# A change to a kernel

A Trainium2 kernel in raw Bass. Each change is traced through the code before it is run; then its result is given, and at the end why.

## The inputs

The reference program's inputs, by name, type and shape:

~~~text
L0_attn_a_x: float32 [16, 256, 128]
L0_attn_a_A_log: float32 [4, 64]
L0_attn_a_Dp: float32 [4, 128]
L0_attn_a_W_in: float32 [4, 512, 128]
L0_attn_a_b_in: float32 [4, 512]
L0_attn_a_W_xp: float32 [4, 64, 256]
L0_attn_a_b_xp: float32 [4, 64]
L0_attn_a_W_dt: float32 [4, 128, 256]
L0_attn_a_b_dt: float32 [4, 128]
L0_attn_a_W_out: float32 [4, 128, 256]
L0_attn_a_b_out: float32 [4, 128]
L0_attn_a_W_qkv: float32 [4, 384, 128]
L0_attn_a_b_qkv: float32 [4, 384]
L0_attn_a_W_ao: float32 [4, 128, 128]
L0_attn_a_b_ao: float32 [4, 128]
L0_attn_a_g1: float32 [4, 128]
L0_attn_a_be1: float32 [4, 128]
L0_attn_a_g2: float32 [4, 128]
L0_attn_a_be2: float32 [4, 128]
L0_attn_a_W_f1: float32 [4, 512, 128]
L0_attn_a_b_f1: float32 [4, 512]
L0_attn_a_W_f2: float32 [4, 128, 512]
L0_attn_a_b_f2: float32 [4, 128]
L0_attn_b_Wq: float32 [128, 128]
L0_attn_b_bq: float32 [128]
L0_attn_b_Wk: float32 [128, 128]
L0_attn_b_bk: float32 [128]
L0_attn_b_Wv: float32 [128, 128]
L0_attn_b_bv: float32 [128]
L0_attn_b_Wo: float32 [128, 128]
L0_attn_b_bo: float32 [128]
L0_attn_b_sample_idx: int32 [35]
L0_ffn_router_w: float32 [128, 16]
L0_ffn_expert_bias: float32 [16]
L0_ffn_shared_w1: float32 [1, 128, 512]
L0_ffn_shared_w2: float32 [1, 128, 512]
L0_ffn_shared_w3: float32 [1, 512, 128]
L0_ffn_routed_w1: float32 [16, 128, 128]
L0_ffn_routed_w2: float32 [16, 128, 128]
L0_ffn_routed_w3: float32 [16, 128, 128]
~~~

## The kernel

This version passes the check below. Parts that the changes do not touch are left out, as marked.

~~~python
from contextlib import ExitStack
import concourse.bass as bass
from concourse import mybir
F32 = mybir.dt.float32
F32R = mybir.dt.float32r
I32 = mybir.dt.int32
ALU = mybir.AluOpType
ACT = mybir.ActivationFunctionType
AX = mybir.AxisListType
ds = bass.ds
P = 128
BATCH, SEQ, D = 16, 256, 128
# ... lines 13 to 15 left out
LAYERS, STATES, HEADS, DH = 4, 64, 16, 8
# ... lines 17 to 25 left out
GROUPS = 4
# ... lines 27 to 43 left out
def build_program(nc, x_d, mw_d, xp_d, tw_d, w12_d, gw_d, idx_d, out_d):
    ctx = ExitStack()
    with ctx:
        def sem(name):
            return ctx.enter_context(nc.semaphore(name))
        base = (nc.sbuf_base + 63) // 64 * 64
        top = [base]
        def at(name, shape, dt=F32, where=None):
            where = top if where is None else where
            n = 4
            for s in shape[1:]:
                n *= s
            t = nc.alloc_sbuf_tensor_at(name, shape, dt, offset=where[0])
            where[0] += (n + 63) // 64 * 64
            return t
        streams = at("streams", [P, 2 * TOK])
        xa = streams[:, 0:TOK]
        res = streams[:, TOK:2 * TOK]
        mw = at("mw", [P, MCOLS])
        tw = at("tw", [P, TCOLS])
        wxp = at("wxp", [P, 2, 2, P])
        w1h = at("w1h", [P, BLOCKS, D], F32R)
        w1l = at("w1l", [P, BLOCKS, D], F32R)
        w2h = at("w2h", [P, BLOCKS, D], F32R)
        w2l = at("w2l", [P, BLOCKS, D], F32R)
        gw = at("gw", [P, GCOLS])
        ident = at("ident", [P, P])
        center = at("center", [P, P])
        average = at("average", [P, P])
# ... lines 73 to 79 stand in the diff
            a, m = MW[name]
            return mw[:, a + k:a + k + (m if n is None else n)]
        def T(name, k=0, n=None):
            a, m = TW[name]
            return tw[:, a + k:a + k + (m if n is None else n)]
        def G(name, k=0, n=None):
            a, m = GW[name]
            return gw[:, a + k:a + k + (m if n is None else n)]
        w = [work + (3 * 16 + 3 * 4 + 3 * 4) * 1024]
        sq = at("sq", [P, 2, CH], where=w)
        logv = at("logv", [P, 2, CH], where=w)
        rstd = at("rstd", [P, 2, CH], where=w)
        unit = at("unit", [P, 2, CH], where=w)
        w = [work]
        xi = at("xi", [P, 2, TOK], where=w)
# ... lines 95 to 110 left out
        assert w[0] <= end
# ... lines 112 to 140 left out
        before = at("before", [P, ntile], where=w)
        w3h = at("w3h", [P, BLOCKS * D], F32R, where=w)
        w3l = at("w3l", [P, BLOCKS * D], F32R, where=w)
        assert w[0] <= end
# ... lines 145 to 158 left out
        maskb = at("maskb", [P, SEQ], where=w)
        selo = at("selo", [P, SEQ], where=w)
        vmean = at("vmean", [P, 3], where=w)
        xsum = at("xsum", [P, 3], where=w)
        assert w[0] <= end, (w[0], end)
        w = [work]
        hqk = [at(f"hqk{r}", [P, 2, 4, SEQ], F32R, where=w) for r in range(4)]
        hvx = [at(f"hvx{r}", [P, 2, 4, 4, 32], where=w) for r in range(4)]
        hxs = at("hxs", [P, SEQ], where=w)
        hqk32 = at("hqk32", [P, 2, SEQ], where=w)
        hqks = at("hqks", [P, 3, 2, SEQ], F32R, where=w)
        hpt = at("hpt", [P, 4, 4, 2, SEQ], where=w)
        assert w[0] >= work + 88 * 1024
        hmt = at("hmt", [32, SEQ], F32R, where=w)
        hmx = at("hmx", [P, 4, 2, HEADS], where=w)
# ... lines 174 to 179 stand in the diff
        w = [work + (3 * 16 + 3 * 4 + 3 * 4) * 1024]
        idx_i = at("idx_i", [P, SAMPLES], I32, where=w)
        idx_f = at("idx_f", [P, SAMPLES], where=w)
        idx_n = at("idx_n", [P, SAMPLES], where=w)
        idx_c = at("idx_c", [P, SAMPLES], I32, where=w)
        xg = at("xg", [P, BATCH, SC], where=w)
        ksg = at("ksg", [P, BATCH, SC], where=w)
        headmask = at("headmask", [P, HEADS], where=w)
        kbd = at("kbd", [P, 2, HEADS, SC], where=w)
        qf = at("qf", [P, 2, SEQ], where=w)
        mxq = at("mxq", [P, 2, 2, HEADS], where=w)
        mall = at("mall", [P, 2, BATCH, HEADS], where=w)
        mrow = at("mrow", [P, 2, SEQ], where=w)
        mwork = at("mwork", [P, 2, SEQ], where=w)
        mtop = at("mtop", [P, 2, 8], where=w)
# ... lines 195 to 198 left out
        ps = ctx.enter_context(nc.psum_tensor("ps", [P, 8, CH], F32))
# ... lines 200 to 203 left out
        def counter(name, n=1):
            s = sem(name)
            counted[s.name] = (s, n)
            return s
# ... lines 208 to 231 left out
        waited = sem("waited")
# ... lines 233 to 270 left out
        m3_skip = counter("m3_skip")
# ... lines 272 to 313 left out
        hd_q = counter("hd_q", 2)
        hd_hi = counter("hd_hi")
        hd_parts = counter("hd_parts")
        hd_spill = counter("hd_spill", 64)
        hd_scat = counter("hd_scat", 64)
        hd_am = counter("hd_am", 16)
        hd_max = counter("hd_max", 16)
        hd_mhi = counter("hd_mhi")
        hd_mlo = counter("hd_mlo")
        hd_tp = counter("hd_tp")
        hd_mt = counter("hd_mt")
        hd_mx = counter("hd_mx", 32)
        hd_sc = counter("hd_sc", 8)
        hd_exp = counter("hd_exp", 8)
        hd_vp = counter("hd_vp")
# ... lines 329 to 335 stand in the diff
        hd_aop = counter("hd_aop")
        hd_ao = counter("hd_ao")
        hd_bp = counter("hd_bp")
        hd_bo = counter("hd_bo")
        at_xm = counter("at_xm")
        at_vmp = counter("at_vmp")
        at_vm = counter("at_vm")
        at_sel = counter("at_sel")
        at_mask = counter("at_mask", 16)
        b_kbd = counter("b_kbd")
        b_q = counter("b_q")
        b_qf = counter("b_qf")
        b_s = counter("b_s", 2)
        b_mx = counter("b_mx", 2)
        b_m = counter("b_m", 2)
        def nth(s, c, k=0):
            n = counted[s.name][1]
            return n * c + (n * CREDIT + k + 1)
        def every(s, c):
            n = counted[s.name][1]
            return n * c + n * (CREDIT + 1)
# ... lines 357 to 368 left out
        def sequences(eng, step, last):
            step(0, 0, 0, first=True)
            with eng.Fori(0, 4) as i:
                for k in range(3):
                    step(i * 3 + (1 + k), i + (1 + k) // 3, (1 + k) % 3)
            step(13, 4, 1)
            step(14, 4, 2, proj=False)
            step(15, 5, 0, nxt=False, proj=False)
            last()
        def heads(eng, step, last):
            step(0, 0, first=True)
            with eng.Fori(0, 3) as i:
                for k in range(4):
                    step(i * 4 + (1 + k), (1 + k) % 4)
            step(13, 1, n3=False)
            step(14, 2, n2=False, n3=False)
            step(15, 3, n1=False, n2=False, n3=False)
            last()
# ... lines 387 to 390 left out
        def _(sp):
            for c in range(NC):
                sp.dma_start(res[:, c * CH:(c + 1) * CH], x_d[:, c * CH:(c + 1) * CH]).then_inc(load_x[c], 16)
            for s, n in counted.values():
                sp.sem_inc(s, CREDIT * n)
# ... lines 396 to 412 left out
            def attention(e, probsparse):
# ... lines 414 to 419 left out
                def spill_qk(b, third, r, first=False):
                    B = e * BATCH + b
                    if not first:
# ... lines 423 to 426 left out
                def spread_qk(b, r):
                    B = e * BATCH + b
                    sp.wait_ge(at_spill, every(at_spill, B))
# ... lines 430 to 441 left out
                def step(b, third, r, nxt=True, proj=True, first=False):
# ... lines 443 to 446 left out
                    if probsparse and not first:
# ... lines 448 to 452 left out
                for b in (0, 1):
                    spill_qk(b, 0, b, first=b == 0)
                    spread_qk(b, b)
                send_max(0, 0, 0)
                sequences(sp, step, (lambda: send_mask(15)) if probsparse else (lambda: None))
            def head_attention(l):
                def spill(b):
                    B = l * BATCH + b
                    sp.wait_ge(hd_parts, nth(hd_parts, B))
                    sp.wait_ge(hd_scat, every(hd_scat, B - 1))
                    rows = hqk_d.rearrange("g d t a j n -> j (g d) (t a) n")
                    for j in range(4):
                        sp.dma_start(rows[j], hqks[32 * j:32 * j + 32].bitcast(F32).rearrange("p t a n -> p (t a) n"))\
                          .then_inc(hd_spill, 16)
                def scatter(b, r):
                    B = l * BATCH + b
                    sp.wait_ge(hd_spill, every(hd_spill, B))
                    sp.wait_ge(hd_sc, nth(hd_sc, B - 4, 7))
                    rows = hqk_d.rearrange("g d t a j n -> g (d t) a j n")
                    for g in range(GROUPS):
                        sp.dma_start(hqk[r][32 * g:32 * g + 24].bitcast(F32), rows[g]).then_inc(hd_scat, 16)
                def send_max(b, r):
                    B = l * BATCH + b
                    sp.wait_ge(hd_mt, nth(hd_mt, B))
# ... lines 477 to 483 stand in the diff
                        send_max(b + 1, (r + 1) % 4)
                    if n3:
                        scatter(b + 3, (r + 3) % 4)
                for b in range(3):
# ... lines 488 to 494 stand in the diff
                load_layer(l + 1)
                sp.wait_ge(pool_step, cleared(l))
                sp.sem_inc(waited, 1)
                head_attention(l)
                sp.wait_ge(hd_ao, every(hd_ao, l * BATCH + (BATCH - 1)))
                sp.sem_inc(waited, 1)
                load_attention(l + 1)
                sp.wait_ge(f_out, every(f_out, l * NC + (NC - 1)))
                sp.sem_inc(waited, 1)
                load_network(l + 1)
            passed(sp, LN_B)
            sp.dma_start(idx_i[:], idx_d).then_inc(load_i, 16)
            sp.wait_ge(mask_ready, 1)
            for h in range(2):
                sp.dma_start(mask_d.rearrange("(g r d) n -> g r d n", g=2, d=DH)[h],
# ... lines 510 to 520 left out
        def _(pe):
            mm = nc.tensor.matmul
            def norm(n, src, ready=None, hooks=None):
                def quad(q):
# ... lines 525 to 530 left out
                    def variance(k):
# ... lines 532 to 535 left out
                        if hooks and (q, k) in hooks:
                            hooks[q, k]()
# ... lines 538 to 544 left out
                if hooks:
# ... lines 546 to 550 left out
            def m1(l):
                with pe.Fori(0, NC // 2) as i:
                    for u in range(2):
                        C = l * NC + i * 2 + u
                        if u == 0:
                            pe.wait_ge(f_out, every(f_out, l * NC - 1))
# ... lines 557 to 564 left out
            def m2(l):
                with pe.Fori(0, NC // 2) as i:
                    for u in range(2):
                        C = l * NC + i * 2 + u
                        if u == 0:
                            pe.wait_ge(m1_evac, every(m1_evac, l * NC + (NC - 1)))
# ... lines 571 to 591 left out
            def m3(l):
                with pe.Fori(0, NC // 4) as i:
# ... lines 594 to 609 left out
                    pe.wait_ge(m2_uin, every(m2_uin, l * NC + (NC - 1)))
# ... lines 611 to 651 left out
            def attention(e, probsparse, part="middle"):
# ... lines 653 to 683 left out
                def scores(b, p, r):
                    B = e * BATCH + b
                    if p % 4 == 0:
                        pe.wait_ge(at_mx[p // 4], every(at_mx[p // 4], B))
# ... lines 688 to 726 left out
                def step(b, third, r, nxt=True, proj=True, first=False):
                    B = e * BATCH + b
                    t, rn = third + (r + 1) // 3, (r + 1) % 3
                    for p in range(8):
# ... lines 731 to 740 left out
                        if p == 1:
                            if not first:
# ... lines 743 to 746 left out
                        if p == 2:
                            values(b, 0, r)
                            if not first:
                                pe.wait_ge(at_ml, nth(at_ml, B, 1))
                                to_rows(b - 1, 0)
                        if p == 3 and not first:
                            to_rows(b - 1, 1)
                        if p == 4:
                            values(b, 1, r)
                            if proj:
                                if first:
# ... lines 758 to 768 left out
                        if p == 6:
                            values(b, 2, r)
                            if not first:
# ... lines 772 to 776 left out
                        if p == 7 and not first:
# ... lines 778 to 783 left out
                if part == "end":
# ... lines 785 to 793 left out
                sequences(pe, step, last)
            def head_attention(l, part="middle"):
# ... lines 796 to 819 left out
                def values(b, j, r):
                    B = l * BATCH + b
                    pe.wait_ge(hd_exp, nth(hd_exp, B, 2 * j + 1))
                    if j == 0:
                        pe.wait_ge(hd_raw, nth(hd_raw, B - 1))
                        pe.wait_ge(hd_v, nth(hd_v, B))
                    for kt in range(2):
                        for g in range(GROUPS):
                            last = mm(ps[32 * g:32 * g + 32, 6, (j // 2) * SEQ:(j // 2 + 1) * SEQ],
                                      hvx[r][:, kt, g, j, :], hpt[:, j, g, kt, :],
                                      start=j % 2 + kt == 0, stop=j % 2 + kt == 2)
                    last.then_inc(hd_pv, 1)
                def maxima(b):
                    pe.wait_ge(hd_mlo, nth(hd_mlo, l * BATCH + b))
                    for qt in range(2):
# ... lines 835 to 844 stand in the diff
                        last = mm(ps[:, 7, 0:SEQ], T("wo", x * D, D), hon[:, x, :], start=x == 0, stop=x == 1)
                    last.then_inc(hd_aop, 1)
                def value_bias():
                    for x in range(2):
                        last = mm(ps[:, 7, 0:1], T("wo", x * D, D), T("bv", x, 1), start=x == 0, stop=x == 1)
                    last.then_inc(hd_bp, 1)
                def step(b, r, first=False, n1=True, n2=True, n3=True):
                    B = l * BATCH + b
                    for p in range(8):
                        if p == 0:
                            pe.wait_ge(hd_mx, every(hd_mx, B))
                        if p == 4 and n2:
                            pe.wait_ge(hd_scat, every(hd_scat, B + 2))
                        ahead, o, ra = (1, 8 + 2 * p, (r + 1) % 4) if p < 4 else (2, 2 * p - 8, (r + 2) % 4)
                        both = n1 if p < 4 else n2
# ... lines 860 to 862 left out
                                pe.wait_ge(hd_max, nth(hd_max, B + ahead, o + u - 2))
                                row(o + u, ra, 0)
                            score(2 * p + u, r, 0)
                            if both:
                                row(o + u, ra, 1).then_inc(hd_am, 1)
                            last = score(2 * p + u, r, 1)
                        last.then_inc(hd_sc, 1)
                        if p == 0 and n1:
                            pe.wait_ge(hd_mt, nth(hd_mt, B))
                            pe.wait_ge(hd_ao, nth(hd_ao, B - 2))
                            project_v(b + 1)
                        if p == 1 and not first:
                            values(b - 1, 3, (r + 3) % 4)
                        if p == 2 and n3:
                            pe.wait_ge(hd_v, nth(hd_v, B + 1))
# ... lines 878 to 898 stand in the diff
                        if p == 7 and not first:
# ... lines 900 to 906 stand in the diff
                def first_qk():
                    pe.wait_ge(m3_res, every(m3_res, l * NC + (NC - 1)))
                    pe.wait_ge(ln_aff, nth(ln_aff, l * (2 * NC)))
                    project_qk(0)
                def first_v():
                    pe.wait_ge(hd_q, nth(hd_q, l * BATCH, 1))
                    project_v(0)
                def second_qk():
                    pe.wait_ge(hd_v, nth(hd_v, l * BATCH))
                    project_qk(1)
                def third_qk():
# ... lines 918 to 933 stand in the diff
                    if o == 8:
                        pe.wait_ge(hd_q, nth(hd_q, l * BATCH + 2, 1))
                        value_bias()
                    rows(0, o, 0)
                pe.wait_ge(hd_scat, every(hd_scat, l * BATCH + 1))
                for o in range(8):
                    if o == 2:
                        pe.wait_ge(hd_bo, nth(hd_bo, l))
                        maxima(0)
                    rows(1, o, 1)
                heads(pe, step, last)
            def all_of(steps):
                for step in steps:
                    step()
            def router(n, c):
                def step():
# ... lines 950 to 955 left out
                return step
# ... lines 957 to 1000 left out
            def choose():
# ... lines 1002 to 1023 left out
                pe.wait_ge(b_m, every(b_m, BATCH - 1))
# ... lines 1025 to 1029 left out
            gate(pe, SETUP)
            norm(0, res, ready=lambda c: pe.wait_ge(load_x[c], 16), hooks={"apart": None})
            gate(pe, LN0)
            gate(pe, SPLIT)
            with pe.Fori(0, LAYERS) as l:
                pe.wait_ge(load_m, l * 48 + 48)
                pe.sem_inc(waited, 1)
                m1(l)
                m2(l)
                m3(l)
                pe.wait_ge(load_t, l * 16 + 16)
                begin = head_attention(l, "begin")
                norm(l * 2 + 1, xa, ready=lambda c: pe.wait_ge(m3_res, nth(m3_res, l * NC + c)),
                     hooks={(0, 2): begin[0], (1, 0): begin[1], (1, 2): begin[2], (1, 3): begin[3]})
                pe.wait_ge(ln_unit, every(ln_unit, l * (2 * NC) + (2 * NC - 1)))
# ... lines 1045 to 1051 stand in the diff
            gate(pe, STAGE_A)
            pe.wait_ge(load_g, 32)
            norm(9, res, ready=lambda c: pe.wait_ge(add_res, nth(add_res, c)), hooks=routers(9))
            router(9, NC - 2)()
            router(9, NC - 1)()
            gates(0)
            experts(0)
            gate(pe, EXP_F1)
            norm(10, res)
            gate(pe, LN_B)
            pe.wait_ge(load_t, (LAYERS + 1) * 16)
            choose()
            gate(pe, CHOOSE)
            all_of(attention(0, True, "begin"))
            attention(0, True)
            last = attention(0, True, "end")
            norm(11, res, ready=lambda c: pe.wait_ge(at_ao, nth(at_ao, c * 2 + 1)),
                 hooks={**routers(11), (0, 0): last[0], (0, 1): last[1], (0, 2): last[2], (0, 3): last[3],
# ... lines 1070 to 1076 left out
        def _(act):
            A = nc.scalar.activation
            def norm(n, hooks=None):
                def quad(q):
                    def square(k):
# ... lines 1082 to 1084 left out
                        A(sq[:, k % 2, :], ps[:, k, :], ACT.Square).then_inc(ln_sq, 1)
                    square(0)
                    square(1)
                    for k in range(4):
# ... lines 1089 to 1091 left out
                        A(logv[:, k % 2, :], ps[:, 4 + k % 2, :], ACT.Ln, bias=acol[:, 3:4]).then_inc(ln_log, 1)
# ... lines 1093 to 1096 left out
                        A(rstd[:, k % 2, :], logv[:, k % 2, :], ACT.Exp, scale=-0.5).then_inc(ln_rstd, 1)
                        if hooks and (q, k) in hooks:
                            hooks[q, k]()
                if hooks:
# ... lines 1101 to 1105 left out
            def m1(l):
                act.preload_act_table(ACT.Silu)
                with act.Fori(0, NC // 2) as i:
                    for u in range(2):
                        C = l * NC + i * 2 + u
                        for o in range(4):
# ... lines 1112 to 1115 left out
                            A(dst, ps[:, 4 * u + o, :], ACT.Silu, bias=M("b_in", o, 1)).then_inc(m1_evac, 1)
            def m2(l):
                A(acol[:, 0:1], M("A_log"), ACT.Exp).then_inc(acol_exp, 1)
                act.wait_ge(acol_neg, l + CREDIT + 1)
                act.sem_inc(waited, 1)
                with act.Fori(0, NC // 2) as i:
                    for u in range(2):
# ... lines 1123 to 1125 left out
                        A(absd[:, u, :], ps[:, u, :], ACT.Abs, bias=M("b_dt")).then_inc(m2_abs, 1)
                        act.wait_ge(m2_abs, nth(m2_abs, C))
                        A(absd[:, u, :], absd[:, u, :], ACT.Exp, scale=-1.0).then_inc(m2_exp, 1)
                        act.wait_ge(m2_exp, nth(m2_exp, C))
                        act.wait_ge(m2_delta, nth(m2_delta, C - 2))
                        A(logd[:, u, :], absd[:, u, :], ACT.Ln, bias=1.0).then_inc(m2_log, 1)
                    for u in range(2):
# ... lines 1133 to 1135 left out
                        A(adisc[:, u, :], ps[:, 2 + u, 0:SEQ], ACT.Exp, scale=acol[:, 1:2]).then_inc(m2_adisc, 1)
            def m3(l):
                A(acol[:, 2:3], M("Dp"), ACT.Identity, bias=1.0).then_inc(acol_skip, 1)
                act.wait_ge(acol_skip, l + CREDIT + 1)
                act.sem_inc(waited, 1)
                with act.Fori(0, NC // 2) as i:
                    for u in range(2):
                        act.wait_ge(m3_res, nth(m3_res, l * NC + i * 2 + u - 2))
                        A(xd[:, u, :], xa[:, ds((i * 2 + u) * CH, CH)], ACT.Identity, scale=acol[:, 2:3],
                          bias=M("b_out")).then_inc(m3_skip, 1)
            def f(l):
                act.preload_act_table(ACT.Gelu)
                with act.Fori(0, NC // 2) as i:
                    for u in range(2):
                        C = l * NC + i * 2 + u
                        for o in range(4):
# ... lines 1152 to 1154 left out
                            A(hid[:, o // 2, o % 2, :], ps[:, o, :], ACT.Gelu, bias=M("b_f1", o, 1)).then_inc(f_g, 1)
            def attention(e, probsparse, part="middle"):
                def high(b):
                    B = e * BATCH + b
                    act.wait_ge(at_proj, nth(at_proj, B, 0))
                    act.wait_ge(at_spill, every(at_spill, B - 1))
                    for dst, bias, at_ in ((qks[:, 0, 0:2, :], "bq", 0), (qks[:, 1, 0:3:2, :], "bk", SEQ)):
                        A(dst, ps[:, 7, at_:at_ + SEQ].unsqueeze(1).broadcast_to([P, 2, SEQ]), ACT.Identity,
                          bias=T(bias)).then_inc(at_hi, 1)
                def minus_max(b, half):
                    B = e * BATCH + b
                    act.wait_ge(at_tp, nth(at_tp, B, half))
                    act.wait_ge(at_mx[half], every(at_mx[half], B - 1))
                    A(mh[:, half, :], ps[0:8, 7, 0:SEQ], ACT.Identity, scale=-1.0).then_inc(at_mh, 1)
                def exps(b, p):
# ... lines 1170 to 1173 left out
                    A(pt[:, j % 2, 2 * (p % 2):2 * (p % 2) + 2, :, :],
                      ps[:, 2 + 2 * (p % 2):4 + 2 * (p % 2), :], ACT.Exp, scale=QSCALE).then_inc(at_exp, 1)
                def evac(b, j):
# ... lines 1177 to 1179 left out
                    A(oraw[:, j, :], ps[:, 6, (j % 2) * SEQ:(j % 2 + 1) * SEQ], ACT.Copy).then_inc(at_oev, 1)
                def columns(b, r):
                    B = e * BATCH + b
                    act.wait_ge(at_aop, nth(at_aop, B - 1))
                    if probsparse:
                        act.wait_ge(at_sel, nth(at_sel, b))
                        A(onT[:], selo[:], ACT.Identity, bias=vmean[:, r:r + 1]).then_inc(at_ob, 1)
                    else:
                        act.wait_ge(at_obp, nth(at_obp, B))
                        A(onT[:], ps[:, 7, 0:SEQ], ACT.Copy).then_inc(at_ob, 1)
                def step(b, third, r, nxt=True, proj=True, first=False):
                    for p in range(8):
                        if p == 7 and not first:
                            columns(b - 1, (r + 2) % 3)
# ... lines 1194 to 1196 left out
                        if p == 1:
                            if not first:
# ... lines 1199 to 1206 left out
                if part == "end":
                    return [lambda: columns(15, 0)]
# ... lines 1209 to 1211 left out
                sequences(act, step, last)
            def head_attention(l, part="middle"):
                def evac_qk(b):
# ... lines 1215 to 1217 left out
                    for a, bias in enumerate(("bq", "bk")):
                        A(hqk32[:, a, :], ps[:, 7, a * SEQ:(a + 1) * SEQ], ACT.Identity, bias=T(bias)).then_inc(hd_q, 1)
                def lay_v(b, r):
                    B = l * BATCH + b
                    act.wait_ge(hd_vp, nth(hd_vp, B))
                    A(hvx[r][:].rearrange("p t g j c -> p (t g j c)").rearrange("p (x c) -> p x c", c=64)
                      [:, :, 0:48].rearrange("p x (y c) -> p x y c", c=8)[:, :, 0:6:5, :],
                      ps[:, 7, 0:SEQ].rearrange("p (x y d) -> p x y d", y=2, d=DH), ACT.Copy).then_inc(hd_v, 1)
                def max_rows(b):
                    B = l * BATCH + b
                    act.wait_ge(hd_tp, nth(hd_tp, B))
                    act.wait_ge(hd_mx, every(hd_mx, B - 1))
                    A(hmt[:], ps[0:32, 7, 0:SEQ], ACT.Copy).then_inc(hd_mt, 1)
                def exps(b, p):
                    B = l * BATCH + b
                    j, g = p // 2, 2 * (p % 2)
                    act.wait_ge(hd_sc, nth(hd_sc, B, p))
                    act.wait_ge(hd_pv, nth(hd_pv, B - 1, j))
                    A(hpt[:, j, g:g + 2, :, :], ps[:, 2 + g:4 + g, :], ACT.Exp, scale=QSCALE).then_inc(hd_exp, 1)
                def raw(b):
# ... lines 1238 to 1249 stand in the diff
                    for p in range(8):
                        exps(b, p)
                        if p == 0 and n1:
                            lay_v(b + 1, (r + 1) % 4)
                        if p == 1 and not first:
                            raw(b - 1)
                        if p == 2 and n3:
                            evac_qk(b + 3)
                        if p == 4 and not first:
                            reciprocal(b - 1)
                        if p == 5 and n1:
                            max_rows(b + 1)
                def first_v():
                    act.wait_ge(pool_step, cleared(l))
                    lay_v(0, 0)
                if part == "begin":
                    return [lambda: evac_qk(0), first_v, lambda: evac_qk(1)]
                if part == "end":
# ... lines 1268 to 1270 left out
                A(hbo[:], ps[:, 7, 0:1], ACT.Identity, bias=T("bo")).then_inc(hd_bo, 1)
                max_rows(0)
                heads(act, step, lambda: raw(15))
            def gates(n):
                act.wait_ge(gates_clear, n + 1)
                for row in (0, 32):
                    A(esel[row:row + EXPERTS], ident[0:EXPERTS, 0:EXPERTS].unsqueeze(2)
                      .broadcast_to([EXPERTS, EXPERTS, P]), ACT.Copy)
                act.wait_ge(pe_step, pe_steps[n])
                A(sg[:].rearrange("p t e -> p (t e)"), ps[:, 6, :], ACT.Sigmoid).then_inc(act_step, 1)
                A(w3h[:], G("w3"), ACT.Copy).then_inc(w3_high, 1)
                act.preload_act_table(ACT.Silu)
                split(n, 0, 0)
                for c in range(NC):
                    act.wait_ge(gates_rows, n * NC + c + 1)
                    A(gateT[0:EXPERTS, c * CH:(c + 1) * CH], ps[0:EXPERTS, c, :], ACT.Copy).then_inc(gates_high, 1)
            def split(n, c, u):
                act.wait_ge(e_w, nth(e_w, n * NC + c - 2, BLOCKS - 1))
                A(xh[:, u, :], streams[:, ds(c * CH, CH)], ACT.Copy).then_inc(e_xh, 1)
            def experts(n):
                with act.Fori(0, NC // 2) as i:
                    for u in range(2):
                        C = n * NC + i * 2 + u
                        for k in range(BLOCKS):
# ... lines 1295 to 1298 left out
                            A(sil[:, k % 2, :], ps[:, k % 2, :], ACT.Silu).then_inc(e_s, 1)
                            for b in {0: (), BLOCKS - 1: (k - 1, k)}.get(k, (k - 1,)):
                                act.wait_ge(e_m, nth(e_m, C, b))
                                act.wait_ge(e_w, nth(e_w, C, b - 4))
                                A(hhh[:, b % 4, :], hh[:, b % 2, :], ACT.Copy).then_inc(e_hi, 1)
# ... lines 1304 to 1308 left out
            for n, (h_, l_) in enumerate(((w1h, w1l), (w2h, w2l))):
                A(h_[:].rearrange("p k n -> p (k n)"), w12raw[:, n, :], ACT.Copy).then_inc(act_step, 1)
            gate(act, SPLIT)
            with act.Fori(0, LAYERS) as l:
                act.wait_ge(load_m, l * 48 + 48)
                act.sem_inc(waited, 1)
# ... lines 1315 to 1320 left out
                norm(l * 2 + 1, hooks={(0, 3): begin[0], (1, 1): begin[1], (1, 3): begin[2]})
                head_attention(l)
                norm(l * 2 + 2, hooks={(0, 0): head_attention(l, "end")[0]})
                act.wait_ge(load_f, l * 16 + 16)
                act.sem_inc(waited, 1)
# ... lines 1326 to 1337 left out
            for g in range(2):
                A(ksg[:, 8 * g:8 * g + 8, :], ps[:, g, 0:8 * SC].rearrange("p (b s) -> p b s", s=SC), ACT.Identity,
                  bias=T("bk")).then_inc(sampled, 1)
            with act.Fori(0, BATCH // 2) as i:
                for u in range(2):
# ... lines 1343 to 1345 left out
                    A(qf[:, u, :], ps[:, u, 0:SEQ], ACT.Identity, bias=T("bq")).then_inc(b_qf, 1)
            gate(act, CHOOSE)
            for step in attention(0, True, "begin"):
                step()
            attention(0, True)
            norm(11, hooks={(0, 1): attention(0, True, "end")[0]})
# ... lines 1352 to 1355 left out
        def _(dve):
# ... lines 1357 to 1362 left out
            def norm(n, dst=None, added=False, gain=None, hooks=None):
# ... lines 1364 to 1367 left out
                def quad(q):
# ... lines 1369 to 1377 left out
                    def affine(k):
# ... lines 1379 to 1382 left out
                        if hooks and (q, k) in hooks:
                            hooks[q, k]()
                    def ahead(k):
                        if hooks and ("before", q, k) in hooks:
                            hooks["before", q, k]()
# ... lines 1388 to 1393 left out
                if hooks:
# ... lines 1395 to 1464 left out
            def f(l):
# ... lines 1466 to 1474 left out
                dve.wait_ge(ln_aff, every(ln_aff, l * (2 * NC) + (2 * NC - 1)))
# ... lines 1476 to 1481 left out
            def attention(e, probsparse, part="middle"):
# ... lines 1483 to 1519 left out
                def select(b, r):
                    dve.wait_ge(at_obp, nth(at_obp, e * BATCH + b))
                    dve.wait_ge(at_mask, every(at_mask, b))
# ... lines 1523 to 1530 left out
                def step(b, third, r, nxt=True, proj=True, first=False):
                    rn = (r + 1) % 3
                    for p in range(8):
# ... lines 1534 to 1543 left out
                        if p in (2, 3) and not first:
# ... lines 1545 to 1555 left out
                        if p == 6 and probsparse and not first:
                            select(b - 1, (r + 2) % 3)
                        if p == 7 and not first:
# ... lines 1559 to 1573 left out
                if part == "end":
# ... lines 1575 to 1579 left out
                sequences(dve, step, lambda: None)
            def head_attention(l, part="middle"):
# ... lines 1582 to 1595 left out
                def add_out(b):
                    B = l * BATCH + b
                    dve.wait_ge(hd_aop, nth(hd_aop, B))
                    V.scalar_tensor_tensor(xa[:, ds(b * SEQ, SEQ)], ps[:, 7, 0:SEQ], hbo[:],
                                           xa[:, ds(b * SEQ, SEQ)], ALU.add, ALU.add).then_inc(hd_ao, 1)
                def step(b, r, first=False, n1=True, n2=True, n3=True):
                    for p in range(8):
                        ahead, o, ra = (1, 8 + 2 * p, (r + 1) % 4) if p < 4 else (2, 2 * p - 8, (r + 2) % 4)
                        if n1 if p < 4 else n2:
                            maxima(b + ahead, o, ra)
                            maxima(b + ahead, o + 1, ra)
                        if p == 3 and n1:
                            minus_max(b + 1, (r + 1) % 4)
                        if p == 7 and not first:
                            add_out(b - 1)
                if part == "end":
# ... lines 1612 to 1617 left out
                heads(dve, step, lambda: None)
# ... lines 1619 to 1745 left out
            with dve.Fori(0, LAYERS) as l:
                dve.wait_ge(load_m, l * 48 + 48)
                dve.sem_inc(waited, 1)
# ... lines 1749 to 1752 left out
                dve.sem_inc(waited, 1)
                dve.wait_ge(load_t, l * 16 + 16)
                dve.sem_inc(waited, 1)
                norm(l * 2 + 1, gain=("g1", "be1"), hooks={"apart": None})
                head_attention(l)
                end = head_attention(l, "end")
                norm(l * 2 + 2, gain=("g2", "be2"),
                     hooks={(0, 2): end[0],
# ... lines 1761 to 1773 left out
            for step in attention(0, True, "begin"):
                step()
            attention(0, True)
            end = attention(0, True, "end")
            norm(11, xa, hooks={("before", 0, 0): end[0], ("before", 0, 1): end[1], (0, 0): end[2]})
# ... lines 1779 to 1782 left out
        def _(pool):
            G_ = nc.gpsimd
            def weight_parts(high, low, w, step, ready):
                G_.tensor_copy(high[:], w).then_inc(split_step, 1)
                pool.wait_ge(split_step, step)
                pool.sem_inc(waited, 1)
                G_.tensor_tensor(low[:], w, high[:].bitcast(F32), ALU.subtract).then_inc(ready, 1)
            def clear_queries():
                for r in range(2):
                    G_.memset(qv[r][:].bitcast(F32), 0.0)
            def clear_operands(n):
                for r in range(3):
                    G_.memset(vx[r][:], 0.0)
                G_.memset(qv[2][:].bitcast(F32), 0.0).then_inc(pool_step, 1)
                pool.wait_ge(pool_step, n + 1)
                pool.sem_inc(waited, 1)
                for r in range(3):
                    last = G_.memset(vx[r][:, :, :, DH:DH + 1], 1.0)
                last.then_inc(pool_step, 1)
                pool.wait_ge(pool_step, n + 2)
                pool.sem_inc(waited, 1)
                for r in range(3):
                    last = G_.memset(k4[r][96:P].bitcast(F32), 1.0)
                last.then_inc(pool_step, 1)
                pool.wait_ge(pool_step, n + 3)
                pool.sem_inc(waited, 1)
            def attention(e, probsparse):
                with pool.Fori(0, BATCH // 2) as i:
                    for u in range(2):
                        b = i * 2 + u
                        pool.wait_ge(at_proj, nth(at_proj, e * BATCH + b - 1, 1))
                        G_.tensor_copy(xs[:], xa[:, ds(b * SEQ, SEQ)]).then_inc(at_xs, 1)
            def clear_heads():
                for r in range(4):
                    G_.memset(hqk[r][:, 1].bitcast(F32), 1.0)
            def clear_values(l):
                for r in range(4):
                    last = G_.memset(hvx[r][:], 0.0)
                last.then_inc(pool_step, 1)
                pool.wait_ge(pool_step, cleared(l) - 1)
# ... lines 1823 to 1829 stand in the diff
                    B = l * BATCH + b
                    pool.wait_ge(hd_vp, nth(hd_vp, B - 1))
                    pool.sem_inc(waited, 1)
                    G_.tensor_copy(hxs[:], xa[:, ds(b * SEQ, SEQ)]).then_inc(hd_xs, 1)
                def parts(b):
                    B = l * BATCH + b
                    pool.wait_ge(hd_q, nth(hd_q, B, 1))
                    pool.wait_ge(hd_spill, every(hd_spill, B - 1))
                    pool.sem_inc(waited, 1)
                    G_.tensor_copy(hqks[:, 0:2, 0, :], hqk32[:, 0, :].unsqueeze(1).broadcast_to([P, 2, SEQ]))
                    G_.tensor_copy(hqks[:, 0:3:2, 1, :], hqk32[:, 1, :].unsqueeze(1).broadcast_to([P, 2, SEQ]))\
                      .then_inc(hd_hi, 1)
                    pool.wait_ge(hd_hi, nth(hd_hi, B))
                    G_.tensor_tensor(hqks[:, 2, 0, :], hqk32[:, 0, :], hqks[:, 0, 0, :].bitcast(F32), ALU.subtract)
                    G_.tensor_tensor(hqks[:, 1, 1, :], hqk32[:, 1, :], hqks[:, 0, 1, :].bitcast(F32), ALU.subtract)\
                      .then_inc(hd_parts, 1)
                def divide(b):
                    B = l * BATCH + b
                    pool.wait_ge(hd_rec, nth(hd_rec, B))
                    pool.wait_ge(hd_aop, nth(hd_aop, B - 1))
                    G_.tensor_tensor(hon[:], hraw[:], hrec[:], ALU.mult).then_inc(hd_on, 1)
                def step(b, r, first=False, n1=True, n2=True, n3=True):
                    if n3:
                        parts(b + 3)
                    if not first:
                        divide(b - 1)
                    if n2:
                        copy_x(b + 2)
                pool.wait_ge(ln_aff, nth(ln_aff, l * (2 * NC)))
                copy_x(0)
                parts(0)
                copy_x(1)
# ... lines 1862 to 1867 stand in the diff
                G_.memset(esel[:].bitcast(F32), 0.0).then_inc(gates_clear, 1)
            def experts(n):
                pool.wait_ge(w3_high, n + 1)
                G_.tensor_tensor(w3l[:], G("w3"), w3h[:].bitcast(F32), ALU.subtract).then_inc(w3_set, 1)
                with pool.Fori(0, NC // 2) as i:
                    for u in range(2):
                        for k in range(BLOCKS):
                            pool.wait_ge(e_hi, nth(e_hi, n * NC + i * 2 + u, k))
                            G_.tensor_tensor(hhlo[:, k % 4, :], hh[:, k % 2, :], hhh[:, k % 4, :].bitcast(F32),
                                             ALU.subtract).then_inc(e_lo, 1)
            def diagonal(t, value):
                G_.affine_select(out=t, in_=t, compare_op=ALU.not_equal, fill=value, base=0, pattern=[[-1, P]],
                                 channel_multiplier=1)
            G_.memset(wxp[:], 0.0)
            G_.memset(ident[:], 0.0)
# ... lines 1883 to 1898 stand in the diff
                pool.drain().then_inc(pool_step, 1)
                pool.wait_ge(pool_step, hb + 1)
                G_.memset(halfsum[hb * STATES:(hb + 1) * STATES, hb, :], 1.0)
            gate(pool, SETUP)
            gate(pool, LN0)
            gate(pool, SPLIT)
            pool.wait_ge(load_m, 48)
            weight_parts(winh, winl, M("win"), 1, win_set)
            with pool.Fori(0, LAYERS) as l:
                pool.wait_ge(m2_u, every(m2_u, l * NC + (NC - 1)))
                pool.sem_inc(waited, 1)
                clear_heads()
                pool.wait_ge(m3_y, every(m3_y, l * NC + (NC - 1)))
                pool.sem_inc(waited, 1)
                clear_values(l)
                head_attention(l)
                pool.wait_ge(load_f, l * 16 + 16)
                pool.sem_inc(waited, 1)
                pool.wait_ge(hd_ao, every(hd_ao, l * BATCH + (BATCH - 1)))
                pool.sem_inc(waited, 1)
                weight_parts(wf1h, wf1l, M("wf1"), l * 2 + 2, wf1_set)
                pool.wait_ge(load_m, l * 48 + 96)
                pool.sem_inc(waited, 1)
# ... lines 1922 to 1929 left out
            G_.memset(headmask[:], 1.0).then_inc(pool_step, 1)
            pool.wait_ge(pool_step, cleared(LAYERS - 1) + 4)
            G_.affine_select(out=headmask[:], in_=headmask[:], compare_op=ALU.is_ge, fill=0.0, base=0,
                             pattern=[[-DH, HEADS]], channel_multiplier=1).then_inc(pool_step, 1)
            pool.wait_ge(pool_step, cleared(LAYERS - 1) + 5)
            G_.affine_select(out=headmask[:], in_=headmask[:], compare_op=ALU.is_ge, fill=0.0, base=DH - 1,
                             pattern=[[DH, HEADS]], channel_multiplier=-1)
            pool.wait_ge(idx_ready, 1)
            xn = xa[:].rearrange("p (b s) -> p b s", s=SEQ)
            with pool.Fori(0, POOL_FIVES) as g:
                at_ = [pool.value_load(idx_c[0:1, ds(g * 5 + k, 1)], min_val=0, max_val=SEQ - 1) for k in range(5)]
                for k in range(5):
                    G_.tensor_copy(xg[:, :, ds(g * 5 + k, 1)], xn[:, :, ds(at_[k], 1)]).then_inc(column_taken, 1)
            pool.wait_ge(column_taken, 5 * POOL_FIVES)
            pool.sem_inc(taken, 1)
            pool.wait_ge(sampled, 2)
            with pool.Fori(0, BATCH // 2) as i:
                for u in range(2):
                    b = i * 2 + u
                    pool.wait_ge(b_s, nth(b_s, b - 2, 1))
                    G_.tensor_tensor(kbd[:, u], ksg[:, ds(b, 1), :].broadcast_to([P, HEADS, SC]),
# ... lines 1951 to 1954 left out
            pool.wait_ge(at_ao, every(at_ao, BATCH - 1))
# ... lines 1956 to 1958 left out
def kernel(**inputs):
# ... lines 1960 to 1966 left out
    def fill(out, table, **parts):
# ... lines 1968 to 1972 left out
    def columns(v):
# ... lines 1974 to 1977 left out
    for l in range(LAYERS):
        fill(mws[l], MW, win=m["W_in"][l].T, wdt=blocks(m["W_dt"][l]), wout=blocks(m["W_out"][l]), wf1=m["W_f1"][l].T,
             wf2=blocks(m["W_f2"][l]), b_in=columns(m["b_in"][l]), b_dt=m["b_dt"][l], b_xp=np.tile(m["b_xp"][l], 2),
             b_out=m["b_out"][l], Dp=m["Dp"][l], A_log=np.tile(m["A_log"][l], 2), g1=m["g1"][l], be1=m["be1"][l],
             g2=m["g2"][l], be2=m["be2"][l], b_f1=columns(m["b_f1"][l]), b_f2=m["b_f2"][l])
# ... lines 1983 to 1989 left out
        fill(tws[l], TW, wq=wq[:, slots], wk=wk[:, slots], wv=wv, wo=wo, bq=bq[slots], bk=bk[slots], bo=m["b_ao"][l],
             bv=bo)
    mws[LAYERS], xps[LAYERS] = mws[LAYERS - 1], xps[LAYERS - 1]
    fill(tws[LAYERS], TW, wq=b["Wq"].T, wk=b["Wk"].T, wv=b["Wv"].T, wo=np.concatenate([b["Wo"].T, np.zeros((D, D), np.float32)], 1),
# ... lines 1994 to 1998 left out
    fill(gws, GW, w3=w3, router=g["router_w"], ebias=np.broadcast_to(g["expert_bias"], (P, EXPERTS)))
# ... lines 2000 to 2010 left out
~~~

## The check

Each version is built for the chip and then run in the instruction-level simulator with its race detector on. The run must end, and the outputs must be finite and agree with the reference within bounds. A version can fail by a data race, a semaphore race, a deadlock, NaN or inf, wrong values, a read of memory that it has not written, or a refusal by the build. The simulator fills memory that was never written with NaN and refuses most reads of bytes that still belong to an earlier tile. The race detector takes semaphore waits and drains, with what follows from them, as order. Queue order serves between TensorE's matmuls and transposes, except in the row-tile case below; on another engine it does not order a compute instruction's write after an earlier compute instruction's read, whatever the distance. It also counts as data races, when nothing orders them, two engines on one PSUM bank and 32-partition quadrant, reads included; two matmuls from different row tiles of one tiling mode into one bank and quadrant; and two Pool instructions in which different Q7 cores both read or both write the same 16 partitions, the cores being counted from each operand's start partition. A wait on an engine's compute instruction covers its earlier compute instructions. Most reads of SBUF or PSUM bytes last written under another tensor's name are refused, padding included.

## Change 1, to the kernel above

~~~diff
--- before.py
+++ after.py
@@ -73,7 +73,6 @@
         halfavg = at("halfavg", [P, 2, P])
         halfsum = at("halfsum", [P, 2, P])
         acol = at("acol", [P, 5])
-        spread = at("spread", [P, P])
         work = top[0]
         end = nc.sbuf_usable_end
         def M(name, k=0, n=None):
@@ -174,6 +173,7 @@
         hhl = at("hhl", [P, 2, 2, HEADS], F32R, where=w)
         hraw = at("hraw", [P, 2, SEQ], where=w)
         hrec = at("hrec", [P, 2, SEQ], where=w)
+        hden = at("hden", [P, 2, SEQ], where=w)
         hon = at("hon", [P, 2, SEQ], where=w)
         hbo = at("hbo", [P, 1], where=w)
         assert w[0] <= end, (w[0], end)
@@ -329,7 +329,7 @@
         hd_v = counter("hd_v")
         hd_pv = counter("hd_pv", 4)
         hd_raw = counter("hd_raw")
-        hd_sel = counter("hd_sel")
+        hd_den = counter("hd_den", 64)
         hd_ln = counter("hd_ln")
         hd_rec = counter("hd_rec")
         hd_on = counter("hd_on")
@@ -477,7 +477,16 @@
                     for part in range(2):
                         sp.dma_start(hqk[r][24 + part:P:32, 0].bitcast(F32),
                                      hmt[16 * part:16 * part + 16].bitcast(F32)).then_inc(hd_mx, 16)
+                def send_sums(b):
+                    B = l * BATCH + b
+                    sp.wait_ge(hd_raw, nth(hd_raw, B))
+                    sp.sem_inc(waited, 1)
+                    sp.wait_ge(hd_ln, nth(hd_ln, B - 1))
+                    for g in range(GROUPS):
+                        sp.dma_start(hden[32 * g:32 * g + 16], hraw[32 * g + 16:32 * g + 32]).then_inc(hd_den, 16)
                 def step(b, r, first=False, n1=True, n2=True, n3=True):
+                    if not first:
+                        send_sums(b - 1)
                     if n3:
                         spill(b + 3)
                     if n1:
@@ -488,7 +497,7 @@
                     spill(b)
                     scatter(b, b)
                 send_max(0, 0)
-                heads(sp, step, lambda: None)
+                heads(sp, step, lambda: send_sums(15))
             with sp.Fori(0, LAYERS) as l:
                 sp.wait_ge(m3_res, every(m3_res, l * NC + (NC - 1)))
                 sp.sem_inc(waited, 1)
@@ -835,10 +844,6 @@
                         last = nc.tensor.transpose(ps[0:32, 7, qt * P:(qt + 1) * P],
                                                    hhl[:, qt].bitcast(F32).rearrange("p x h -> p (x h)"), ident[:])
                     last.then_inc(hd_tp, 1)
-                def sums(b):
-                    pe.wait_ge(hd_raw, nth(hd_raw, l * BATCH + b))
-                    mm(ps[:, 7, :], spread[:], hraw[:].rearrange("p x n -> p (x n)"), start=True, stop=True)\
-                        .then_inc(hd_sel, 1)
                 def out(b):
                     pe.wait_ge(hd_on, nth(hd_on, l * BATCH + b))
                     for x in range(2):
@@ -878,21 +883,13 @@
                             project_qk(b + 3)
                         if p == 3:
                             values(b, 0, r)
-                        if p == 4 and not first:
-                            if n3:
-                                pe.wait_ge(hd_q, nth(hd_q, B + 3, 1))
-                            elif n1:
-                                pe.wait_ge(hd_v, nth(hd_v, B + 1))
-                            else:
-                                pe.wait_ge(hd_ao, nth(hd_ao, B - 2))
-                            sums(b - 1)
                         if p == 5:
                             values(b, 1, r)
                             if n1:
-                                if first:
+                                if n3:
                                     pe.wait_ge(hd_q, nth(hd_q, B + 3, 1))
                                 else:
-                                    pe.wait_ge(hd_ln, nth(hd_ln, B - 1))
+                                    pe.wait_ge(hd_v, nth(hd_v, B + 1))
                                 maxima(b + 1)
                         if p == 6:
                             values(b, 2, r)
@@ -900,7 +897,7 @@
                             if n1:
                                 pe.wait_ge(hd_mt, nth(hd_mt, B + 1))
                             else:
-                                pe.wait_ge(hd_ln, nth(hd_ln, B - 1))
+                                pe.wait_ge(hd_ao, nth(hd_ao, B - 2))
                             out(b - 1)
                 def last():
                     values(15, 3, 3)
@@ -918,16 +915,13 @@
                     pe.wait_ge(hd_q, nth(hd_q, l * BATCH + 1, 1))
                     pe.wait_ge(ln_aff, nth(ln_aff, l * (2 * NC) + 1))
                     project_qk(2)
-                def last_sums():
+                def last_out():
                     pe.wait_ge(hd_ao, nth(hd_ao, l * BATCH + 14))
-                    sums(15)
-                def last_out():
-                    pe.wait_ge(hd_ln, nth(hd_ln, l * BATCH + 15))
                     out(15)
                 if part == "begin":
                     return [first_qk, first_v, second_qk, third_qk]
                 if part == "end":
-                    return [last_sums, last_out]
+                    return [last_out]
                 pe.wait_ge(ln_aff, every(ln_aff, l * (2 * NC) + (NC - 1)))
                 pe.wait_ge(hd_scat, every(hd_scat, l * BATCH))
                 for o in range(HEADS):
@@ -1045,7 +1039,7 @@
                 head_attention(l)
                 end = head_attention(l, "end")
                 norm(l * 2 + 2, xa, ready=lambda c: pe.wait_ge(hd_ao, nth(hd_ao, l * BATCH + c * 2 + 1)),
-                     hooks={(0, 0): end[0], (0, 1): end[1]})
+                     hooks={(0, 1): end[0]})
                 pe.wait_ge(load_f, l * 16 + 16)
                 pe.sem_inc(waited, 1)
                 f(l)
@@ -1238,12 +1232,13 @@
                     B = l * BATCH + b
                     act.wait_ge(hd_pv, nth(hd_pv, B, 3))
                     act.wait_ge(hd_on, nth(hd_on, B - 1))
+                    act.wait_ge(hd_den, every(hd_den, B - 1))
                     A(hraw[:].rearrange("p x n -> p (x n)"), ps[:, 6, :], ACT.Copy).then_inc(hd_raw, 1)
                 def reciprocal(b):
                     B = l * BATCH + b
-                    act.wait_ge(hd_sel, nth(hd_sel, B))
+                    act.wait_ge(hd_den, every(hd_den, B))
                     act.wait_ge(hd_on, nth(hd_on, B - 1))
-                    A(hrec[:].rearrange("p x n -> p (x n)"), ps[:, 7, :], ACT.Ln).then_inc(hd_ln, 1)
+                    A(hrec[:], hden[:], ACT.Ln).then_inc(hd_ln, 1)
                     act.wait_ge(hd_ln, nth(hd_ln, B))
                     A(hrec[:], hrec[:], ACT.Exp, scale=-1.0).then_inc(hd_rec, 1)
                 def step(b, r, first=False, n1=True, n2=True, n3=True):
@@ -1823,7 +1818,7 @@
                 pool.sem_inc(waited, 1)
                 for r in range(4):
                     last = G_.memset(hvx[r][:].rearrange("p t g j c -> p (t g j c)").rearrange("p (x c) -> p x c", c=64)
-                                     [:, :, 16:50:33], 1.0)
+                                     .rearrange("p x (y c) -> p x y c", c=8)[:, :, 2:8:5, :], 1.0)
                 last.then_inc(pool_step, 1)
             def head_attention(l):
                 def copy_x(b):
@@ -1862,6 +1857,8 @@
                 parts(1)
                 parts(2)
                 pool.wait_ge(ln_aff, every(ln_aff, l * (2 * NC) + (NC - 1)))
+                pool.sem_inc(waited, 1)
+                G_.memset(hden[:], 1.0)
                 heads(pool, step, lambda: divide(15))
             def clear_gates():
                 G_.memset(gateT[:].bitcast(F32), 0.0)
@@ -1883,16 +1880,10 @@
             G_.memset(center[:], -1.0 / P)
             G_.memset(average[:], 1.0 / P)
             G_.memset(halfavg[:], 0.0)
-            G_.memset(spread[:], 0.0)
             G_.memset(halfsum[:], 0.0).then_inc(setup_done, 1)
             pool.wait_ge(setup_done, 1)
             diagonal(ident[:], 1.0)
             diagonal(center[:], 1.0 - 1.0 / P)
-            columns = spread[:].rearrange("p (g m) -> p g m", g=GROUPS)
-            for first, n, source in ((0, 8, 16), (8, 8, 17), (16, 16, 16)):
-                t = columns[:, :, first:first + n]
-                G_.affine_select(out=t, in_=t, compare_op=ALU.not_equal, fill=1.0, base=-source,
-                                 pattern=[[-32, GROUPS], [0, n]], channel_multiplier=1)
             for hb in range(2):
                 G_.memset(halfavg[:, hb, hb * STATES:(hb + 1) * STATES], 1.0 / P)
             for hb in range(2):
~~~

### Trace

**Step 1, the hunks.**
- `spread` [P,P] is removed, so `work` moves down 512 bytes.
- `hden` [P,2,SEQ] (2 KiB) is placed between `hrec` and `hon`.
- Counter `hd_sel` becomes `hd_den`, 64 per item.
- SP gains `send_sums`: four DMAs from `hraw` to `hden`, called at the head of every step but the first, and for 15 at the end.
- PE loses `sums` (bank 7). The waits before `maxima` and `out` change, `last_sums` goes, and the norm hook (0,0) goes.
- ACT: `raw` also waits on `hd_den`; `reciprocal` reads `hden` instead of bank 7.
- Pool: the ones in `hvx` move; `hden` is memset once per layer; the setup of `spread` goes.

**Step 2, columns of ones.** A 64-wide block of `hvx` holds j even (columns 0–31) and j odd (32–63). `lay_v` writes y=0 and y=5, that is 0–7 and 40–47. The new slice `[:, :, 2:8:5, :]` takes y=2 and y=7, columns 16–23 and 56–63, which are 16–23 of j even and 24–31 of j odd. These are disjoint from the values. `values` accumulates j=0,1 in one half of bank 6 and j=2,3 in the other, so rows 16–23 of each group carry the sums of j even and rows 24–31 those of j odd. Values of j even sit in rows 0–7 and of j odd in 8–15. The DMA takes rows 32g+16..32g+31 to 32g..32g+15, so each value row gets its own denominator, and both halves travel in `[16,2,256]`. The memset pattern has three free dims (16, 2, 8), stepping along the partition only.

**Step 3, rows 16–31 of `hden`.** They hold 1.0: Ln gives 0, Exp gives 1, and `hon` there equals the sums, finite. Does `wo` weigh these rows? Earlier, row 16 gave 1 and row 17 a ratio of two sums, both nonzero, so their weights had to be zero. Rows 18–31 were zero before and are now sums. The construction of `wo` is left out; a slot layout with zeros in the padding fits rows 16 and 17, though no printed line settles rows 18–31.

**Step 4, does the memset of `hden` precede the first DMA?** The memset has no increment of its own. Pool runs it before `heads`, whose step 0 runs `parts(3)`, ending in `.then_inc(hd_parts, 1)`. SP step 0 runs `spill(3)`, which waits `nth(hd_parts, B)` for item 3, and only SP step 1 calls `send_sums(0)`. A wait on an engine's compute instruction covers its earlier compute instructions, so the order is there, and ACT inherits it through `hd_den`.

**Step 5, the memset against earlier users of those bytes.** `sq` through `unit` lie at work+72 to 88 KiB, and the assert puts `hmt` at 88 KiB or above, so `hden` is clear of them. The memset follows `every(ln_aff, l*(2*NC)+(NC-1))`, so the norm and the `m3_res` before it are done. Against the previous layer, Pool's `divide(15)` waited on `hd_rec`, which follows the last read of `hden`. Every layer rewrites all of `hden`, so no older name's bytes are read.

**Step 6, `hden` and `hraw` within a layer.**
- `hden` written while ACT reads it? `send_sums(b)` waits `nth(hd_ln, B - 1)`, the Ln of the previous item.
- `hraw` overwritten while the DMA reads? `raw(b)` waits `every(hd_den, B - 1)` and `hd_on` of B-1.
- Partial counts? The Trainium skill's DMA page warns that DMAs in flight on one semaphore can fill each other's count. `every(hd_den, B)` asks for all four of item B; those of B+1 start after `hd_ln` of B, which ACT raises after that wait. For B=0, `raw` and the `hd_ln` wait use the credits, and `hd_den` is registered in `counted`.

**Step 7, progress.** SP step b now blocks on `hd_raw` of b-1, raised at ACT step b, p=1, after PE `values(b-1,3)` at p=1.
- Steps p=0 and 1 need `hd_mx` of b, sent in SP step b-1, and rows whose `hd_scat` PE awaited one step before.
- p=4 needs `hd_scat` of b+2, also SP step b-1.
- `spill(b+3)` needs `hd_q` of b+3 from p=2, later than p=1 in any case.
- ACT `reciprocal(b-1)` at p=4 needs `hd_den`, sent first in SP step b.

Middle trip, b=6: `send_sums(5)` follows `raw(5)` and precedes `spill(9)`; no cycle. Last: ACT runs `raw(15)`, then SP `send_sums(15)`. The body of ACT's "end" is left out; the before version needed a reciprocal there, at norm hook (0,0). PE `last_out` sits at (0,1) and gets `hd_on` afterwards.

**Step 8, bank 7 after removing `sums`.** Removed PE waits: `hd_raw`, `hd_q`/`hd_v`/`hd_ao` at p=4, and `hd_ln` at p=5, p=7 and `last_out`. Order of uses in step b: `project_v(b+1)` at p=0 (after `hd_mt` of b and `hd_ao` of b-2), `project_qk(b+3)` at p=2 (after `hd_v`), `maxima(b+1)` at p=5, `out(b-1)` at p=7.
- Steps 0–12: `maxima` waits `hd_q` of b+3, the second read by `evac_qk`.
- Steps 13 and 14: no `project_qk`, so `hd_v` of b+1 covers `lay_v`'s read.
- `out` waits `hd_mt` of b+1 in steps 1–14.
- Step 15: the bank's last reader is `add_out(13)`; `hd_ao` of B-2 is exactly 13.
- `last_out` waits `hd_ao` of 14.

Each write therefore follows the read before it.

**Step 9, bank 6 and the remaining order.** PE's `hd_raw` wait in `sums` also guarded bank 6, but `values(b,0)` still has `pe.wait_ge(hd_raw, nth(hd_raw, B - 1))`. For item 15, `out(15)` waits `hd_on`, which follows `raw(15)` through `hd_rec`. `hon` is guarded by `hd_aop`, `hrec` by `hd_on`; both waits remain.

**Step 10, setup.** The `spread` selects carried no increment, so `pool_step` counts such as `hb + 1` stand. The halved-matrix memsets still follow `setup_done`.

**Step 11, legality and space.** SP copies fp32 to fp32 between SBUF tensors, 16 partitions at matching shapes. ACT reads SBUF with equal shapes on both sides, and Ln sees positive sums or 1. Net growth of the head layout is 2048 − 512 = 1536 bytes; other layouts gain 512. MCOLS, TCOLS and GCOLS are left out, so the total cannot be formed.

**Step 12, weighing.** No fault follows from the printed lines. The riskiest new access is the unsignalled memset of `hden` against the first `send_sums` DMA; SP's `hd_parts` wait for item 3 in step 0 closes it. Residual risks are the space assert and hidden `wo` rows. The forecast is that the version will pass.

Verdict before the run: it passes the check (chance of passing: 85 in 100).

### Result

The version passed the check. It also gave the right result on a Trainium2 chip.

## Why change 1 passed

A near version failed with a data race:

~~~text
RaceCondition: Single-core race (core 0)
WRITE(xd_77) without proper synchronization with prior op WRITE(hden_149) which is Pool instruction #24, but this WRITE is only synchronized with Pool instructions through #19.
Prior Instruction I-13023 :  PL Memset out=[dt.float32@hden_149_set:[[512, 128], [1, 512]]] mode=Const constant=1065353216 
Current Instruction I-6838 : ACT Activation out=[dt.float32@xd_77_set:[[1024, 128], [1, 512]]] in=[dt.float32@streams_49_set:R[Activation_tmp_6836][[8192, 128], [1, 512]], dt.float32@mw_50_set+1030:[[2066, 128], [1, 1]], dt.float32@acol_63_set+2:[[5, 128], [1, 1]], 0] func=ActivationFunctionType.Identity  update:S[m3_skip]++1
~~~

From that version to this one:

~~~diff
--- before.py
+++ after.py
@@ -1811,5 +1811,4 @@
                 for r in range(4):
                     G_.memset(hqk[r][:, 1].bitcast(F32), 1.0)
-                G_.memset(hden[:], 1.0)
             def clear_values(l):
                 for r in range(4):
@@ -1859,4 +1858,6 @@
                 parts(2)
                 pool.wait_ge(ln_aff, every(ln_aff, l * (2 * NC) + (NC - 1)))
+                pool.sem_inc(waited, 1)
+                G_.memset(hden[:], 1.0)
                 heads(pool, step, lambda: divide(15))
             def clear_gates():
~~~

The place most easily broken is the per-layer `G_.memset(hden[:], 1.0)`. `hden` takes bytes that hold other tensors earlier in a layer; the message shows `xd`, which ACT writes in `m3` with `.then_inc(m3_skip, 1)`. Its declaration is left out.

In the near version the memset stood in `clear_heads`, behind only the wait on `m2_u`. ACT's write to `xd` waits on `m3_res` of two chunks earlier, not on that memset. The message says so: the write is ordered only with Pool instructions through #19, and the memset is #24.

The passing version puts the memset after `every(ln_aff, l * (2 * NC) + (NC - 1))`. PE's norm takes each chunk after `m3_res` of that chunk, so the last affine follows the layer's m3. That `m3_res` also follows the read of `xd` is likely; its lines are left out.

The later side holds too: step 0's `parts(3)` raises `hd_parts`, SP awaits it in `spill(3)` before `send_sums(0)`, and `hd_den` carries the order to ACT. The deciding rule comes from the check: only waits, drains and what follows from them order two engines. The overlap comes from the message.

The trace in hindsight. The forecast was right. Step 5 decided it: the memset follows the `ln_aff` wait, "so the norm and the m3_res before it are done". It tested overlap by address only against `sq` through `unit` and did not name `xd`. Step 12 ranked the memset against the first DMA as riskiest; the near run broke on the memset's earlier side instead. Step 3 on the weights of rows 18–31, step 7 on ACT's "end" and step 11 on the space total rested on left-out lines. The pass settles the space, the absence of a hang and, within the check's bounds, those weights; the chip result agrees on the values.

To carry over. When a memset on Pool is added to a tensor that shares bytes with another phase's tensors, check that a wait before it covers the last use of every earlier tenant, as well as that its own readers are ordered after it.
